# A change to a kernel

A Trainium2 kernel in raw Bass. Each change is traced through the code before it is run; then its result is given, and at the end why.

## The inputs

From the reference program:

~~~python
kernel_name = 'mk_vit_tower_d2_tok_img768_r4_309dd5'
~~~

The reference program's inputs, by name, type and shape:

~~~text
x: float32 [16, 3, 96, 96]
L0_tok_W: float32 [192, 768]
L0_tok_b: float32 [192]
L0_tok_pos_emb: float32 [36, 192]
L0_attn_Wq: float32 [192, 192]
L0_attn_Wk: float32 [192, 192]
L0_attn_Wv: float32 [192, 192]
L0_attn_Wo: float32 [192, 192]
L0_attn_gammas: float32 [3]
L0_attn_gn_weight: float32 [192]
L0_attn_gn_bias: float32 [192]
L0_ffn_router_w: float32 [192, 8]
L0_ffn_wi: float32 [8, 192, 768]
L0_ffn_wo: float32 [8, 768, 192]
L1_attn_Wq: float32 [192, 192]
L1_attn_bq: float32 [192]
L1_attn_Wk: float32 [192, 192]
L1_attn_bk: float32 [192]
L1_attn_Wv: float32 [192, 192]
L1_attn_bv: float32 [192]
L1_attn_Wo: float32 [192, 192]
L1_attn_bo: float32 [192]
L1_attn_rel_emb: float32 [65, 16]
L1_ffn_Wg: float32 [192, 4]
L1_ffn_bg: float32 [4]
L1_ffn_Wge: float32 [4, 192, 8]
L1_ffn_bge: float32 [4, 8]
L1_ffn_W1: float32 [32, 192, 768]
L1_ffn_b1: float32 [32, 768]
L1_ffn_W2: float32 [32, 768, 192]
L1_ffn_b2: float32 [32, 192]
~~~

## The kernel

This version passes the check below. Parts that the changes do not touch are left out, as marked.

~~~python
from contextlib import ExitStack
import numpy as np
import concourse.bass as bass
from concourse import mybir
F32 = mybir.dt.float32
F32R = mybir.dt.float32r
BF16 = mybir.dt.bfloat16
I32 = mybir.dt.int32
U32 = mybir.dt.uint32
ALU = mybir.AluOpType
ACT = mybir.ActivationFunctionType
AX_X = mybir.AxisListType.X
NI, NCH, IMG, PATCH = 16, 3, 96, 16
L = (IMG // PATCH) ** 2
FLAT = NCH * PATCH * PATCH
KF = FLAT // 128
TOK = NI * L
NT = -(-TOK // 128)
NP = NT * 128
LAST = TOK - (NT - 1) * 128
D = 192
CC, CP = 2, 96
# ... lines 23 to 25 left out
E = (8, 32)
G, GE = 4, 8
NPAIR = NI // 2
TR = 3 * L
UW = 4 * TR
U = (2, 8)
HALF = TOK // 2
# ... lines 33 to 38 stand in the diff
def constants():
    p = np.arange(128)
# ... lines 41 to 66 left out
def vit_tower(nc, A, out):
    with ExitStack() as ctx:
        def sb(name, shape, dt=F32):
            return ctx.enter_context(nc.sbuf_tensor(name, shape, dt))
        def sem(name):
# ... lines 72 to 77 stand in the diff
        patches = early[:, 0:KF * NP].rearrange("p (k n) -> p k n", k=KF)
        tok_w = early[:, KF * NP:].rearrange("p (k n) -> p k n", k=KF)
        qrel = early[:, 0:NT * 12 * W_REL].rearrange("p (t w) -> p t w", t=NT)
        posb = sb("posb", [128, NT, D])
        tok_b = sb("tok_b", [128, D])
        h = sb("h", [128, NT, D])
        stats = sb("stats", [128, NT, 6])
# ... lines 85 to 89 left out
        xT = sb("xT", [CP, CC, NP])
        wq, wk, wv, wo = [[sb(f"w{n}{l}", [CP, CC, D]) for l in range(2)] for n in "qkvo"]
# ... lines 92 to 97 left out
        gnb = sb("gnb", [CP, CC])
        zero_col = sb("zero_col", [128, 1])
# ... lines 100 to 106 stand in the diff
        top = sb("top", [128, 2, 12])
        psumm = sb("psumm", [128, 8, 12])
# ... lines 109 to 111 left out
        ctxT = sb("ctxT", [CP, CC, NP])
# ... lines 113 to 115 left out
        gsum = sb("gsum", [CP, CC, NI])
        gvar = sb("gvar", [CP, CC, NI])
        gstd = sb("gstd", [CP, CC, NI])
        grs = sb("grs", [CP, CC, NI])
        gscale = sb("gscale", [CP, CC, NI])
        emb_rev = sb("emb_rev", [CP, 6, W_REL])
# ... lines 122 to 127 stand in the diff
        RW = 5
        logit = sb("logit", [128, NT * RW, 8])
        pick = [sb(f"pick{n}", [128, NT * RW, 8]) for n in range(2)]
        rank8 = sb("rank8", [128, NT * RW, 8])
        best = [sb(f"best{n}", [128, NT * RW]) for n in range(2)]
        first = sb("first", [128, NT * RW])
        gate = [sb(f"gate{n}", [128, NT * RW]) for n in range(4)]
        gated = sb("gated", [128, NT * RW, 8])
        comb = sb("comb", [128, NT, 32])
        crest = sb("crest", [128, NT, 32])
# ... lines 138 to 151 stand in the diff
        b2all = sb("b2all", [32, D])
        w1 = sb("w1", [CP, 2, CC, M])
# ... lines 154 to 162 left out
        yw = sb("yw", [128, 2, 2, D], F32R)
        selT = sb("selT", [128, 2, NP], F32R)
        ps = ctx.enter_context(nc.psum_tensor("ps", [128, 8, 512], F32))
        def cst(name, rows=128):
            at, n = WHERE[name]
            return table[0:rows, at:at + n]
        ident = cst("ident")
# ... lines 170 to 176 stand in the diff
        s_pad = sem("pads_zeroed")
        s_posb = sem("pos_plus_bias")
        s_emb = sem("embedding_in_psum")
        s_hemb = sem("embedding_read")
        s_step = [sem(f"vector_step{n}") for n in range(5)]
        s_lnvar = sem("ln_variance")
        s_lnstd = sem("ln_deviation")
        s_xn = sem("normed_rows")
        s_xtp = sem("normed_in_psum")
        s_xt = sem("normed_columns")
        s_gam = sem("gammas_loaded")
        s_pow = sem("powers_ready")
        s_powst = sem("powers_stored")
        s_decay = sem("decay_loaded")
# ... lines 191 to 200 stand in the diff
        s_gq = sem("squared")
        s_gv = sem("group_variance")
        s_gd = sem("group_deviation")
        s_gn = sem("group_normed")
        s_rp = sem("rel_in_psum")
        s_rs = sem("rel_rows_ready")
# ... lines 207 to 210 left out
        (s_rows, s_lp, s_rx, s_re, s_mask, s_rank, s_jcol, s_jrow, s_jobs, s_cbp, s_cbt, s_acc, s_hp, s_hd,
         s_sel, s_inf, s_idx, s_xgp, s_xg, s_yp, s_yw, s_done) = [
            [sem(f"{n}{l}") for l in range(2)] for n in (
# ... lines 214 to 217 left out
                "outputs_ready", "sums_complete")]
# ... lines 219 to 225 stand in the diff
        chunked = "(c p) n -> p c n"
        def key_slot(l, co, n, hh):
            hk = 6 if l else 3
# ... lines 229 to 244 stand in the diff
            sp.dma_start(table[:], A["table"]).then_inc(s_table, 16)
            sp.dma_start(gam[:], A["L0_attn_gammas"].partition_broadcast(L)).then_inc(s_gam, 16)
            for w, n in ((wq, "WqT0"), (wk, "WkT0"), (wv, "WvT0"), (wo, "WoT0")):
                sp.dma_start(w[0][:], A[n].rearrange(chunked, p=CP)).then_inc(s_attw[0], 16)
            for b, n in ((gnw, "L0_attn_gn_weight"), (gnb, "L0_attn_gn_bias")):
                sp.dma_start(b[:], A[n]).then_inc(s_attw[0], 16)
# ... lines 251 to 264 left out
            for k in range(6):
                sp.dma_start(emb_rev[16 * k:16 * k + 16, k, :], A["emb_rev"]).then_inc(s_attw[1], 16)
            sp.dma_start(wr[1][:, :, 0:G], A["L1_ffn_Wg"].rearrange(chunked, p=CP)).then_inc(s_rtw[1], 16)
            for g in range(G):
                sp.dma_start(wr[1][:, :, G + GE * g:G + GE * (g + 1)], A["L1_ffn_Wge"][g].rearrange(chunked, p=CP)).then_inc(s_rtw[1], 16)
            sp.dma_start(rbias[:, 0:G], A["L1_ffn_bg"].partition_broadcast(128)).then_inc(s_rtw[1], 16)
# ... lines 271 to 276 stand in the diff
                def load(j, s, e, first=False):
                    if not first:
                        sp.wait_ge(s_hp[l], j * 2 - 2)
                    sp.dma_start(w1[:, s], W1d[l][bass.ds(e, 1)].rearrange("e (c p) m -> p (e c) m", p=CP)).then_inc(s_w1[l][s], 16)
# ... lines 281 to 293 stand in the diff
            sp.wait_ge(s_rst, 16 * NT)
            for b in range(NI):
                sheared = bass.AP(rel_dram, L * b * 12 * W_REL + L - 1, [[12 * W_REL - 1, L], [W_REL, 12], [1, L]])
# ... lines 297 to 303 stand in the diff
            sp.wait_ge(s_powst, 16)
# ... lines 305 to 307 left out
        def _(pool):
# ... lines 309 to 319 left out
            )):
                if n:
                    pool.wait_ge(s_pad, n)
                pool.memset(pad, 0.0).then_inc(s_pad, 1)
            pool.wait_ge(s_pad, 10)
            pool.wait_ge(s_posld, 48)
            pool.tensor_tensor(posb[:], posb[:], view(tok_b[:], [[0, NT], [1, D]]), ALU.add).then_inc(s_posb, 1)
# ... lines 327 to 332 stand in the diff
            def gathers(l):
                pool.wait_ge(s_rows[l], 16)
                def gather(j, s):
                    pool.wait_ge(s_idx[l], j + 1)
                    pool.sem_inc(s_asked[l], 1)
                    pool.indirect_dma_start(xg[:, s, :], None, rows_dram[l],
                                            bass.IndirectOffsetOnAxis(idx[:, s:s + 1], 0)).then_inc(s_gat[l][s], 16)
                pairs = job_count(pool, l)
                for s in range(2):
                    gather(s, s)
# ... lines 343 to 360 stand in the diff
            gathers(1)
        @block.scalar
        def _(act):
# ... lines 364 to 367 left out
            def norm(k):
                act.wait_ge(s_lnvar, k + 1)
                act.activation(std[:], vare[:], ACT.Sqrt).then_inc(s_lnstd, 1)
                for t in range(NT):
                    n = NT * k + t
                    act.wait_ge(s_xtp, n + 1)
                    act.activation(xT[:, :, t * 128:(t + 1) * 128],
                                   ps[0:CP, 6 + t % 2, 0:256].rearrange("p (c n) -> p c n", c=CC),
                                   ACT.Identity).then_inc(s_xt, 1)
            def attention(l):
# ... lines 378 to 383 stand in the diff
                    act.activation(qT[:, co, n * HALF:(n + 1) * HALF], ps[0:CP, m, 0:HALF], ACT.Identity,
# ... lines 385 to 404 left out
                for u in range(U[l] + 3):
# ... lines 406 to 417 left out
                    if u >= 3:
                        for p in range((u - 3) * per, (u - 2) * per):
                            act.wait_ge(s_ctp[l], p + 1)
                            for c in range(CC):
                                src = view(ps[0:CP, 6 + p % 2, 128 * c:128 * c + 1], [[64, 2], [1, L]])
                                act.activation(ctxT[:, c, 72 * p:72 * p + 72].rearrange("p (i k) -> p i k", k=L), src,
# ... lines 424 to 431 stand in the diff
                if l == 0:
# ... lines 433 to 458 left out
                pairs = job_count(act, l)
# ... lines 460 to 479 left out
        def _(dve):
            stretch, steps = 0, 0
            def step(ins, before=0):
                nonlocal steps
                steps += 1
                ins.then_inc(s_step[stretch], 1)
                dve.wait_ge(s_step[stretch], before + steps)
# ... lines 487 to 498 left out
            while n < L - 1:
                m = min(n, L - 1 - n)
                step(dve.tensor_tensor(powers[:, :, at + n + 1:at + n + m + 1], powers[:, :, at + 1:at + m + 1],
                                       view(powers[:, :, at + n:at + n + 1], [[W_REL, 3], [0, m]]), ALU.mult))
# ... lines 503 to 516 stand in the diff
                dve.tensor_scalar(vare[:], mv[:, :, 1], LN_EPS, None, ALU.add).then_inc(s_lnvar, 1)
                dve.wait_ge(s_lnstd, k + 1)
                step(dve.reciprocal(rstd[:], std[:]))
                for t in range(NT):
                    dve.tensor_scalar(xn[:, t, :], h[:, t, :], mv[:, t, 0:1], rstd[:, t:t + 1], ALU.subtract, ALU.mult).then_inc(s_xn, 1)
            def attention(l):
                nu, per = U[l], NPAIR // U[l]
                hk = 6 if l else 3
                if l:
                    dve.wait_ge(s_attw[1], 16 * 14)
                    dve.tensor_tensor(bkm[:], view(bk[:], [[1, CC], [0, 6]]),
                                      cst("khead1", CP).rearrange("p (c h) -> p c h", c=CC), ALU.mult).then_inc(s_bkm, 1)
                for m in (0, 2):
                    co, n = m // 2, m % 2
                    dve.wait_ge(s_kp[l], m + 1)
                    for hh in range(hk):
                        mcol = WHERE[f"khead{l}"][0] + co * hk + hh
# ... lines 534 to 543 stand in the diff
                    dve.wait_ge(s_decay, 32)
                hw = D // H[l]
                for u in range(nu + 2):
# ... lines 547 to 567 left out
                    if u >= 2:
                        v = u - 2
                        dve.wait_ge(s_cp[l], v + 1)
                        if l:
                            dve.tensor_tensor(ctxr[:, v, :].rearrange("p (h n) -> p h n", n=hw),
                                              ps[:, 4 + v % 2, 0:D].rearrange("p (h n) -> p h n", n=hw),
                                              view(pinv[:, v], [[1, 12], [0, hw]]), ALU.mult).then_inc(s_cn[l], 1)
                        else:
                            for b in range(2):
                                ins = dve.tensor_tensor(
                                    ctxr[:, 4 * v + 2 * b:4 * v + 2 * b + 2, :].rearrange("p g (h n) -> p (g h) n", n=hw),
                                    ps[:, 4 + b, 0:2 * D].rearrange("p (h n) -> p h n", n=hw),
# ... lines 580 to 616 stand in the diff
                ne = E[l]
# ... lines 618 to 624 stand in the diff
                    step(dve.tensor_reduce(gate[0][:, 0:rows], pick[1][:, 0:rows], AX_X, ALU.add))
                    step(dve.reciprocal(gate[1][:, 0:rows], gate[0][:, 0:rows]))
# ... lines 627 to 629 left out
                else:
                    rows = NT * RW
# ... lines 632 to 641 stand in the diff
                    step(dve.scalar_tensor_tensor(out=logit[:].rearrange("p r e -> p (r e)"), in0=pick[0][:].rearrange("p r e -> p (r e)"),
                                                  scalar=LOWEST, in1=logit[:].rearrange("p r e -> p (r e)"), op0=ALU.mult, op1=ALU.add))
                    choose(logit[:], 8, rows, 1)
                    dve.tensor_tensor(gate[0][:], best[1][:], best[0][:], ALU.subtract).then_inc(s_rx[1], 1)
# ... lines 646 to 663 left out
            def list_jobs(l):
# ... lines 665 to 698 stand in the diff
                    dve.tensor_tensor(sel[:, s], view(mine, [[32, NT], [0, 128]]), view(slots, [[0, NT], [1, 128]]),
                                      ALU.is_equal).then_inc(s_sel[l], 1)
                def slots_of(j, s, extra=0):
                    dve.wait_ge(s_inf[l], j + 1)
# ... lines 703 to 712 stand in the diff
                    for s in range(2):
                        j = i * 2 + s
                        step(dve.tensor_copy(cur[:, s, :], nxt[:, s, :]), i * per)
                        dve.tensor_scalar(selT[:, s, :], cst("count")[:, 0:NP], cur[:, s, 0:1], None, ALU.is_equal)
# ... lines 717 to 721 left out
                        dve.scalar_tensor_tensor(out=yw[:, s, 1], in0=y, scalar=w, in1=yw[:, s, 0].bitcast(F32),
                                                 op0=ALU.mult, op1=ALU.subtract).then_inc(s_yw[l], 1)
# ... lines 724 to 742 stand in the diff
            experts(0)
# ... lines 744 to 748 left out
        def _(pe):
# ... lines 750 to 763 stand in the diff
                hk = 6 if l else 3
                pe.wait_ge(s_attw[l], 16 * (14 if l else 6))
                def project(w, bank, co, n):
                    for ci in range(CC):
# ... lines 768 to 777 stand in the diff
                        if r >= 2:
                            pe.wait_ge(s_rs, r - 1)
                        mm(ps[:, 4 + r % 2, 0:6 * W_REL], qT[:, c, t * 128:(t + 1) * 128],
                           emb_rev[:].rearrange("p h w -> p (h w)")).then_inc(s_rp, 1)
# ... lines 782 to 797 stand in the diff
                    if u >= 2:
# ... lines 799 to 810 left out
                def turn_probs(u):
# ... lines 812 to 814 left out
                    for g in range(4):
                        ins = pe.transpose(ps[0:TR, 2 + u % 2, 128 * g:128 * g + 128], prob[:, u % 2, TR * g:TR * g + TR], ident)
# ... lines 817 to 822 stand in the diff
                        pe.wait_ge(s_cn[l], u)
# ... lines 824 to 831 left out
                def turn_context(u):
                    pe.wait_ge(s_cn[l], u + 1)
                    for p in range(u * per, (u + 1) * per):
                        if p >= 2:
                            pe.wait_ge(s_ct[l], 2 * (p - 1))
# ... lines 837 to 843 stand in the diff
                    if 1 <= u <= nu:
# ... lines 845 to 847 left out
                    if u >= 3:
# ... lines 849 to 855 stand in the diff
                                ins = mm(ps[0:CP, 7, NI * d:NI * d + NI], same[:, c, d, :], gsum[:, c, :], c == 0, c == CC - 1)
                        ins.then_inc(s_gp, 1)
                    pe.wait_ge(s_gn, CC)
                else:
                    pe.wait_ge(s_ct[l], CC * NPAIR)
                for t in range(NT):
                    if t >= 2:
                        pe.wait_ge(s_or[l], t - 1)
                    for ci in range(CC):
                        ins = mm(ps[:, t % 2, 0:D], ctxT[:, ci, t * 128:(t + 1) * 128], wo[l][:, ci, :], ci == 0, ci == CC - 1)
# ... lines 866 to 878 stand in the diff
                        mm(ps[:, 6, ne * t:ne * t + ne], upto_bf[:] if r == t else ones_bf[:], mask_bf[:, r, 0:ne], r == 0, r == t)
# ... lines 880 to 887 left out
                for t in range(NT):
# ... lines 889 to 891 left out
                    else:
# ... lines 893 to 899 stand in the diff
                    for t in range(NT):
                        ins = mm(ps[:, 7, 8 * s:8 * s + 5], sel[:, s, t, :], info[:, s, t, :], t == 0, t == NT - 1)
                    ins.then_inc(s_inf[l], 1)
                def turn(i, s):
                    pe.wait_ge(s_gat[l][s], i * 16 + 16)
# ... lines 905 to 908 left out
                def first(i, j, s):
# ... lines 910 to 924 left out
                def scatter(j, s):
                    pe.wait_ge(s_yw[l], j + 2)
                    for t in range(NT):
                        for part in range(2):
# ... lines 929 to 937 stand in the diff
                        j = i * 2 + s
# ... lines 939 to 943 left out
                scatter(pairs * 2 - 1, 1).then_inc(s_done[l], 1)
                pe.wait_ge(s_gat[l][1], pairs * 16 + 16)
# ... lines 946 to 960 stand in the diff
            norm(1)
# ... lines 962 to 992 left out
~~~

## The check

Each version is built for the chip and then run in the instruction-level simulator with its race detector on. The run must end, and the outputs must be finite and agree with the reference within bounds. A version can fail by a data race, a semaphore race, a deadlock, NaN or inf, wrong values, a read of memory that it has not written, or a refusal by the build. The simulator fills memory that was never written with NaN and refuses most reads of bytes that still belong to an earlier tile.

## Change 1, to the kernel above

~~~diff
--- before.py
+++ after.py
@@ -33,6 +33,8 @@
 W_REL = 2 * L - 1
 MAX_REL = 32
 NCHUNK = NT
+MOST_JOBS = 50
+JOBS = 64
 LN_EPS = 1e-5
 GN_EPS = 1e-5
 LOWEST = -3.0e38
@@ -72,6 +74,7 @@
             return ctx.enter_context(nc.semaphore(name))
         rows_dram = [nc.dram_tensor(f"rows{l}", (NP, D), F32).ap() for l in range(2)]
         rel_dram = nc.dram_tensor("reltab", (NP, H[1] * W_REL), F32)
+        value_dram = [nc.dram_tensor(f"values{l}", (NP, D), F32) for l in range(2)]
         decay_dram = nc.dram_tensor("decaytab", (L, H[0] * W_REL), F32)
         table = sb("table", [128, TABLE.shape[1]])
         early = sb("early", [128, KF * (NP + D)])
@@ -100,7 +103,7 @@
         spare = sb("spare", [128, 16])
         qT = sb("qT", [CP, CC, NP])
         kblk = sb("kblk", [CP, CC, NI * 6 * L])
-        xT3 = sb("xT3", [CP, 2, CC, 2, TR])
+        vrow = sb("vrow", [128, NT, D])
         vblk = sb("vblk", [TR, NI, D])
         score = sb("score", [128, 2, UW])
         prob = sb("prob", [128, 2, UW])
@@ -122,6 +125,7 @@
         rel = sb("rel", [128, NPAIR, UW])
         ones_bf = sb("ones_bf", [128, 128], BF16)
         upto_bf = sb("upto_bf", [128, 128], BF16)
+        ident_bf = sb("ident_bf", [128, JOBS], BF16)
         zero_bf = sb("zero_bf", [128, 512], BF16)
         wr = [sb("wr0", [CP, CC, E[0]]), sb("wr1", [CP, CC, G + E[1]])]
         rbias = sb("rbias", [128, G + E[1]])
@@ -138,14 +142,13 @@
         mask_bf = sb("mask_bf", [128, NT, 32], BF16)
         wparts = sb("wparts", [128, NT, 32, 3], BF16)
         pos = sb("pos", [128, NT, 32])
-        count = sb("count", [128, 32])
+        over = sb("over", [128, 32, NCHUNK])
         nchunk = sb("nchunk", [128, 32])
         ends = sb("ends", [128, 32])
-        before = sb("before", [128, 32])
-        begun = sb("begun", [128, 32])
-        job_e = sb("job_e", [128, 2])
+        before = sb("before", [128, 2, 32])
+        job_e = sb("job_e", [128, 2], BF16)
         job_t = sb("job_t", [128, 2])
-        jobs = sb("jobs", [1, 256], I32)
+        jobs = sb("jobs", [1, 2 * JOBS], I32)
         njobs = sb("njobs", [1, 1], I32)
         combT = sb("combT", [32, NP])
         b1all = sb("b1all", [128, 32, MC])
@@ -170,7 +173,7 @@
         def view(ap, dims, offset=0):
             return bass.AP(ap.tensor, ap.offset + offset, [list(ap.ap[0])] + [list(d) for d in dims])
         s_table = sem("table_loaded")
-        s_patch = sem("patches_loaded")
+        s_patch = [sem(f"patches_loaded{k}") for k in range(KF)]
         s_posld = sem("pos_loaded")
         s_attw = [sem("attn0_weights_loaded"), sem("attn1_weights_loaded")]
         s_rtw = [sem("router0_loaded"), sem("router1_loaded")]
@@ -191,10 +194,11 @@
         s_qp, s_q, s_kp, s_kv, s_ka, s_vp, s_vv, s_sp, s_sr, s_sh, s_ex, s_sum, s_ptp, s_pt, s_cp, s_cn, s_ctp, s_ct, s_op, s_or = [
             [sem(f"{n}{l}") for l in range(2)] for n in (
                 "queries_in_psum", "queries_ready", "keys_in_psum", "keys_by_vector", "keys_by_scalar",
-                "values_in_psum", "values_ready", "scores_in_psum", "scores_read", "scores_shifted",
+                "values_masked_pool", "values_masked", "scores_in_psum", "scores_read", "scores_shifted",
                 "exp_ready", "sums_ready", "probsT_in_psum", "probsT_ready", "context_in_psum",
                 "context_ready", "contextT_in_psum", "contextT_ready", "projected", "projected_read")]
-        s_tri = [sem(f"columns_tripled{l}") for l in range(2)]
+        s_vtp, s_vtr = [[sem(f"{n}{l}") for l in range(2)] for n in ("value_rows_in_psum", "value_rows_ready")]
+        s_vst, s_vld = [[sem(f"{n}{l}") for l in range(2)] for n in ("values_stored", "values_loaded")]
         s_gs = sem("group_sums")
         s_gp = sem("group_sums_in_psum")
         s_gc = sem("centred")
@@ -219,7 +223,7 @@
         s_w1, s_w2, s_gat = [[[sem(f"{n}{l}_{s}") for s in range(2)] for l in range(2)]
                              for n in ("w1_loaded", "w2_loaded", "rows_gathered")]
         s_asked = [sem(f"gather_asked{l}") for l in range(2)]
-        s_out = sem("output_ready")
+        s_hmoe = [sem(f"experts_added{l}") for l in range(2)]
         s_stored = sem("output_stored")
         W1d = [A["L0_ffn_wi"], A["L1_ffn_W1"]]
         W2d = [A["L0_ffn_wo"], A["L1_ffn_W2"]]
@@ -229,16 +233,15 @@
             return view(kblk[:, co, 0:1], [[hk * L, NI // 2], [1, L]], (n * NI // 2 * hk + hh) * L)
         def job_count(eng, l):
             eng.wait_ge(s_jobs[l], 1)
-            return eng.snap((eng.value_load(njobs[0:1, 0:1], min_val=1, max_val=64) + 1) // 2)
+            return eng.snap((eng.value_load(njobs[0:1, 0:1], min_val=1, max_val=MOST_JOBS) + 1) // 2)
         def job_expert(eng, l, j):
             return eng.value_load(jobs[0:1, bass.ds(j, 1)], min_val=0, max_val=E[l] - 1)
         block = ctx.enter_context(nc.Block())
         @block.sync
         def _(sp):
-            for half in range(2):
-                k = slice(half * KF // 2, (half + 1) * KF // 2)
-                sp.dma_start(patches[:, k, 0:TOK], A["patchesT"].rearrange("(k p) n -> p k n", p=128)[:, k]).then_inc(s_patch, 16)
-                sp.dma_start(tok_w[:, k, :], A["tok_WT"].rearrange("(k p) n -> p k n", p=128)[:, k]).then_inc(s_patch, 16)
+            for k in range(KF):
+                sp.dma_start(patches[:, k, 0:TOK], A["patchesT"][128 * k:128 * k + 128]).then_inc(s_patch[k], 16)
+                sp.dma_start(tok_w[:, k, :], A["tok_WT"][128 * k:128 * k + 128]).then_inc(s_patch[k], 16)
             sp.dma_start(posb[:, 0:NT - 1, :], A["pos"][0:(NT - 1) * 128].rearrange("(t p) n -> p t n", p=128)).then_inc(s_posld, 16)
             sp.dma_start(posb[0:LAST, NT - 1, :], A["pos"][(NT - 1) * 128:TOK]).then_inc(s_posld, 16)
             sp.dma_start(tok_b[:], A["L0_tok_b"].partition_broadcast(128)).then_inc(s_posld, 16)
@@ -271,6 +274,13 @@
             sp.dma_start(rbias[:, G:], A["L1_ffn_bge"].rearrange("g e -> (g e)").partition_broadcast(128)).then_inc(s_rtw[1], 16)
             sp.dma_start(b1all[:], A["b1T"]).then_inc(s_rtw[1], 16)
             sp.dma_start(b2all[:], A["L1_ffn_b2"]).then_inc(s_rtw[1], 16)
+            def values(l):
+                sp.wait_ge(s_vtr[l], NT)
+                sp.dma_start(value_dram[l].ap().rearrange("(t p) n -> p t n", p=128), vrow[:]).then_inc(s_vst[l], 16)
+                sp.wait_ge(s_vst[l], 16)
+                for r in range(3):
+                    by_image = bass.AP(value_dram[l], 0, [[D, L], [L * D, NI], [1, D]])
+                    sp.dma_start(vblk[r * L:(r + 1) * L], by_image).then_inc(s_vld[l], 16)
             def experts(l):
                 sp.wait_ge(s_xn, NT * (2 * l + 2))
                 sp.dma_start(rows_dram[l].rearrange("(t p) n -> p t n", p=128), xn[:]).then_inc(s_rows[l], 16)
@@ -281,13 +291,18 @@
                     if not first:
                         sp.wait_ge(s_yp[l], j - 1)
                     sp.dma_start(w2[:, s], W2d[l][bass.ds(e, 1)].rearrange("e (c p) m -> p (e c) m", p=128)).then_inc(s_w2[l][s], 16)
+                sp.wait_ge(s_jobs[l], 1)
+                load(0, 0, job_expert(sp, l, 0), first=True)
+                e = job_expert(sp, l, 1)
+                sp.wait_ge(s_gat[l][0], 16)
+                load(1, 1, e, first=True)
                 pairs = job_count(sp, l)
-                for s in range(2):
-                    load(s, s, job_expert(sp, l, s), first=True)
                 with sp.Fori(0, pairs) as i:
                     for s in range(2):
                         load(i * 2 + s + 2, s, job_expert(sp, l, i * 2 + s + 2))
+            values(0)
             experts(0)
+            values(1)
             for t in range(NT):
                 sp.wait_ge(s_rs, 2 * t + 2)
                 sp.dma_start(rel_dram.ap()[t * 128:(t + 1) * 128], qrel[:, t, :]).then_inc(s_rst, 16)
@@ -297,7 +312,7 @@
                 sp.dma_start(rel[64 * (b % 2):64 * (b % 2) + L, b // 2, :].rearrange("p (h k) -> p h k", k=L),
                              sheared).then_inc(s_rel, 16)
             experts(1)
-            sp.wait_ge(s_out, 1)
+            sp.wait_ge(s_hmoe[1], 3)
             sp.dma_start(out[0:(NT - 1) * 128].rearrange("(t p) n -> p t n", p=128), h[:, 0:NT - 1, :]).then_inc(s_stored, 16)
             sp.dma_start(out[(NT - 1) * 128:TOK], h[0:LAST, NT - 1, :]).then_inc(s_stored, 16)
             sp.wait_ge(s_stored, 32)
@@ -327,6 +342,7 @@
             pool.wait_ge(s_table, 16)
             pool.tensor_copy(ones_bf[:], cst("ones")).then_inc(s_pad, 1)
             pool.tensor_copy(upto_bf[:], cst("upto")).then_inc(s_pad, 1)
+            pool.tensor_copy(ident_bf[:], ident[:, 0:JOBS]).then_inc(s_pad, 1)
             for s in range(2):
                 pool.tensor_copy(info[:, s, :, 0], view(cst("row1"), [[0, NT]])).then_inc(s_pad, 1)
                 pool.tensor_copy(info[:, s, :, 1], cst("tile")).then_inc(s_pad, 1)
@@ -343,18 +359,14 @@
                 with pool.Fori(0, pairs) as i:
                     for s in range(2):
                         gather(i * 2 + s + 2, s)
-            def triple(l):
-                pool.wait_ge(s_xt, NT * (2 * l + 1))
-                for p in range(NPAIR):
-                    if p >= 2:
-                        pool.wait_ge(s_vp[l], p - 1)
-                    for i in range(2):
-                        b = 2 * p + i
-                        pool.tensor_copy(xT3[:, p % 2, :, i, :].rearrange("p c (r k) -> p c r k", r=3),
-                                         view(xT[:, 0, L * b:L * b + L], [[NP, CC], [0, 3], [1, L]])).then_inc(s_tri[l], 1)
-            triple(0)
+            def mask_values(l):
+                pool.wait_ge(s_vld[l], 16 * 3)
+                pool.wait_ge(s_table, 16)
+                half = vblk[:, NI // 2:NI, :]
+                pool.tensor_tensor(half, half, view(cst(f"vhead{l}", TR), [[0, NI // 2], [1, D]]), ALU.mult).then_inc(s_vp[l], 1)
+            mask_values(0)
             gathers(0)
-            triple(1)
+            mask_values(1)
             pool.wait_ge(s_attw[1], 16 * 14)
             pool.wait_ge(s_xn, NT * 3)
             pool.tensor_tensor(h[:], h[:], view(bo[:], [[0, NT], [1, D]]), ALU.add).then_inc(s_hbo, 1)
@@ -378,6 +390,9 @@
                 act.wait_ge(s_pad, 6)
                 if l:
                     act.wait_ge(s_attw[1], 16 * 14)
+                for t in range(NT):
+                    act.wait_ge(s_vtp[l], t + 1)
+                    act.activation(vrow[:, t, :], ps[:, 4 + t % 2, 0:D], ACT.Identity).then_inc(s_vtr[l], 1)
                 for m in range(4):
                     co, n = m // 2, m % 2
                     act.wait_ge(s_qp[l], m + 1)
@@ -424,8 +439,9 @@
                                                ACT.Identity, bias=bv[:, c:c + 1] if l else zero_col[0:CP]).then_inc(s_ct[l], 1)
                 if l == 0:
                     table_for(ACT.Sqrt)
-                    act.wait_ge(s_gc, 1)
-                    act.activation(kblk[:, :, 0:TOK], ctxT[:, :, 0:TOK], ACT.Square).then_inc(s_gq, 1)
+                    for c in range(CC):
+                        act.wait_ge(s_gc, c + 1)
+                        act.activation(kblk[:, c, 0:TOK], ctxT[:, c, 0:TOK], ACT.Square).then_inc(s_gq, 1)
                     act.wait_ge(s_gv, 1)
                     act.activation(gstd[:], gvar[:], ACT.Sqrt).then_inc(s_gd, 1)
             def experts(l):
@@ -503,14 +519,16 @@
                 n += m
             dve.tensor_scalar(powers[:], powers[:], 0.125, None, ALU.mult).then_inc(s_pow, 1)
             dve.wait_ge(s_posb, 1)
-            for t in range(NT):
-                dve.wait_ge(s_emb, t + 1)
-                dve.tensor_tensor(h[:, t, :], ps[:, t % 2, 0:D], posb[:, t, :], ALU.add).then_inc(s_hemb, 1)
-            dve.wait_ge(s_hemb, NT)
+            def embed():
+                for t in range(NT + 1):
+                    if t < NT:
+                        dve.wait_ge(s_emb, t + 1)
+                        dve.tensor_tensor(h[:, t, :], ps[:, t, 0:D], posb[:, t, :], ALU.add).then_inc(s_hemb, 1)
+                    if t:
+                        dve.wait_ge(s_hemb, t)
+                        ins = dve.bn_stats(stats[:, t - 1, :], h[:, t - 1, :])
+                step(ins)
             def norm(k):
-                for t in range(NT):
-                    ins = dve.bn_stats(stats[:, t, :], h[:, t, :])
-                step(ins)
                 for t in range(NT):
                     ins = dve.bn_aggr(mv[:, t, :], stats[:, t, :])
                 step(ins)
@@ -534,10 +552,9 @@
                         src = ps[0:CP, m, 0:HALF].rearrange("p (b k) -> p b k", k=L)
                         dve.tensor_scalar(key_slot(l, co, n, hh), src, bk[:, co:co + 1] if l else 0.0,
                                           table[0:CP, mcol:mcol + 1], ALU.add, ALU.mult).then_inc(s_kv[l], 1)
-                for p in range(NPAIR):
-                    dve.wait_ge(s_vp[l], p + 1)
-                    dve.tensor_tensor(vblk[:, 2 * p:2 * p + 2, :], ps[0:TR, 4 + p % 2, 0:2 * D].rearrange("p (i n) -> p i n", i=2),
-                                      view(cst(f"vhead{l}", TR), [[0, 2], [1, D]]), ALU.mult).then_inc(s_vv[l], 1)
+                dve.wait_ge(s_vld[l], 16 * 3)
+                half = vblk[:, 0:NI // 2, :]
+                dve.tensor_tensor(half, half, view(cst(f"vhead{l}", TR), [[0, NI // 2], [1, D]]), ALU.mult).then_inc(s_vv[l], 1)
                 if l:
                     dve.wait_ge(s_rel, 16 * NI)
                 else:
@@ -580,37 +597,48 @@
                                     view(pinv[:, v], [[1, 6], [0, hw]], 6 * b), ALU.mult)
                             ins.then_inc(s_cn[l], 1)
                 if l == 0:
-                    dve.wait_ge(s_ct[0], 2 * NPAIR)
                     c4 = ctxT[:, :, 0:TOK].rearrange("p c (b k) -> p c b k", k=L)
-                    spread = [[NI, CC], [1, NI], [0, L]]
-                    dve.tensor_reduce(gsum[:], c4, AX_X, ALU.add).then_inc(s_gs, 1)
+                    q4 = kblk[:, :, 0:TOK].rearrange("p c (b k) -> p c b k", k=L)
+                    spread = [[1, NI], [0, L]]
+                    for half in range(2):
+                        dve.wait_ge(s_ct[0], NPAIR * (half + 1))
+                        b = slice(half * NI // 2, (half + 1) * NI // 2)
+                        dve.tensor_reduce(gsum[:, :, b], c4[:, :, b], AX_X, ALU.add).then_inc(s_gs, 1)
                     dve.wait_ge(s_gp, 1)
                     step(dve.tensor_scalar(gvar[:], ps[0:CP, 7, 0:CC * NI].rearrange("p (c b) -> p c b", c=CC),
                                            1.0 / (64 * L), None, ALU.mult))
-                    dve.tensor_tensor(c4, c4, view(gvar[:], spread), ALU.subtract).then_inc(s_gc, 1)
-                    dve.wait_ge(s_gq, 1)
-                    dve.tensor_reduce(gsum[:], kblk[:, :, 0:TOK].rearrange("p c (b k) -> p c b k", k=L), AX_X, ALU.add).then_inc(s_gs, 1)
+                    for c in range(CC):
+                        dve.tensor_tensor(c4[:, c], c4[:, c], view(gvar[:, c], spread), ALU.subtract).then_inc(s_gc, 1)
+                    for c in range(CC):
+                        dve.wait_ge(s_gq, c + 1)
+                        dve.tensor_reduce(gsum[:, c], q4[:, c], AX_X, ALU.add).then_inc(s_gs, 1)
                     dve.wait_ge(s_gp, 2)
                     dve.tensor_scalar(gvar[:], ps[0:CP, 7, 0:CC * NI].rearrange("p (c b) -> p c b", c=CC),
                                       1.0 / (64 * L), GN_EPS, ALU.mult, ALU.add).then_inc(s_gv, 1)
                     dve.wait_ge(s_gd, 1)
                     step(dve.reciprocal(grs[:], gstd[:]))
                     step(dve.tensor_tensor(gscale[:], grs[:], view(gnw[:], [[1, CC], [0, NI]]), ALU.mult))
-                    step(dve.tensor_tensor(c4, c4, view(gscale[:], spread), ALU.mult))
+                    for c in range(CC):
+                        ins = dve.tensor_tensor(c4[:, c], c4[:, c], view(gscale[:, c], spread), ALU.mult)
+                    step(ins)
                     for c in range(CC):
                         dve.tensor_scalar(ctxT[:, c, 0:TOK], ctxT[:, c, 0:TOK], gnb[:, c:c + 1], None, ALU.add).then_inc(s_gn, 1)
                 else:
                     dve.wait_ge(s_hbo, 1)
-                for t in range(NT):
-                    dve.wait_ge(s_op[l], t + 1)
-                    dve.tensor_tensor(h[:, t, :], ps[:, t % 2, 0:D], h[:, t, :], ALU.add).then_inc(s_or[l], 1)
-                dve.wait_ge(s_or[l], NT)
+                for t in range(NT + 1):
+                    if t < NT:
+                        dve.wait_ge(s_op[l], t + 1)
+                        dve.tensor_tensor(h[:, t, :], ps[:, t % 2, 0:D], h[:, t, :], ALU.add).then_inc(s_or[l], 1)
+                    if t:
+                        dve.wait_ge(s_or[l], t)
+                        ins = dve.bn_stats(stats[:, t - 1, :], h[:, t - 1, :])
+                step(ins)
             def choose(x, n, rows, which):
                 step(dve.tensor_reduce(best[which][:, 0:rows], x, AX_X, ALU.max))
                 b = view(best[which][:], [[1, rows], [0, 8]])
                 step(dve.tensor_tensor(rank8[:, 0:rows], x, b, ALU.is_equal))
-                step(dve.tensor_scalar(rank8[:, 0:rows], rank8[:, 0:rows], -8.0, None, ALU.mult))
-                step(dve.tensor_tensor(rank8[:, 0:rows], rank8[:, 0:rows], view(cst("eight"), [[0, rows], [1, 8]]), ALU.add))
+                step(dve.scalar_tensor_tensor(out=rank8[:, 0:rows], in0=rank8[:, 0:rows], scalar=-8.0,
+                                              in1=view(cst("eight"), [[0, rows], [1, 8]]), op0=ALU.mult, op1=ALU.add))
                 step(dve.tensor_reduce(first[:, 0:rows], rank8[:, 0:rows], AX_X, ALU.min))
                 step(dve.tensor_tensor(pick[which][:, 0:rows], rank8[:, 0:rows], view(first[:], [[1, rows], [0, 8]]), ALU.is_equal))
             def route(l):
@@ -618,7 +646,7 @@
                 dve.wait_ge(s_lp[l], 1)
                 if l == 0:
                     rows = NT
-                    step(dve.tensor_copy(logit[:, 0:rows, :], ps[:, 7, 0:8 * NT].rearrange("p (t e) -> p t e", e=8)))
+                    step(dve.tensor_copy(logit[:, 0:rows, :], ps[:, 5, 0:8 * NT].rearrange("p (t e) -> p t e", e=8)))
                     step(dve.tensor_reduce(best[0][:, 0:rows], logit[:, 0:rows, :], AX_X, ALU.max))
                     dve.tensor_tensor(pick[0][:, 0:rows], logit[:, 0:rows], view(best[0][:], [[1, rows], [0, 8]]), ALU.subtract).then_inc(s_rx[0], 1)
                     dve.wait_ge(s_re[0], 1)
@@ -632,10 +660,10 @@
                     dve.wait_ge(s_rtw[1], 16 * 9)
                     step(dve.memset(logit[:], LOWEST))
                     l4 = logit[:].rearrange("p (t r) e -> p t r e", r=RW)
-                    step(dve.tensor_tensor(l4[:, :, 0, 0:G], ps[:, 7, 0:36 * NT].rearrange("p (t e) -> p t e", t=NT)[:, :, 0:G],
+                    step(dve.tensor_tensor(l4[:, :, 0, 0:G], ps[:, 5, 0:36 * NT].rearrange("p (t e) -> p t e", t=NT)[:, :, 0:G],
                                            view(rbias[:], [[0, NT], [1, G]]), ALU.add))
                     for t in range(NT):
-                        ins = dve.tensor_tensor(l4[:, t, 1:RW, :], ps[:, 7, 36 * t + G:36 * t + 36].rearrange("p (g e) -> p g e", e=GE),
+                        ins = dve.tensor_tensor(l4[:, t, 1:RW, :], ps[:, 5, 36 * t + G:36 * t + 36].rearrange("p (g e) -> p g e", e=GE),
                                                 rbias[:, G:].rearrange("p (g e) -> p g e", e=GE), ALU.add)
                     step(ins)
                     choose(logit[:], 8, rows, 0)
@@ -665,34 +693,29 @@
                 ne = E[l]
                 dve.wait_ge(s_rank[l], 1)
                 step(dve.tensor_tensor(pos[:, :, 0:ne], ps[:, 6, 0:NT * ne].rearrange("p (t e) -> p t e", t=NT), mask_bf[:, :, 0:ne], ALU.mult))
-                step(dve.tensor_copy(count[:, 0:ne], ps[:, 6, NT * ne:(NT + 1) * ne]))
-                step(dve.tensor_scalar(nchunk[:, 0:ne], count[:, 0:ne], 0.0, None, ALU.is_gt))
-                for c in range(1, NCHUNK):
-                    step(dve.scalar_tensor_tensor(out=nchunk[:, 0:ne], in0=count[:, 0:ne], scalar=128.0 * c, in1=nchunk[:, 0:ne],
-                                                  op0=ALU.is_gt, op1=ALU.add))
+                step(dve.tensor_tensor(over[:, 0:ne, :], view(ps[:, 6, NT * ne:NT * ne + 1], [[1, ne], [0, NCHUNK]]),
+                                       view(cst("tile"), [[0, ne], [1, NCHUNK]]), ALU.is_gt))
+                step(dve.tensor_reduce(nchunk[:, 0:ne], over[:, 0:ne, :], AX_X, ALU.add))
                 step(dve.tensor_tensor_scan(ends[:, 0:ne], cst("ones")[:, 0:ne], nchunk[:, 0:ne], 0.0, ALU.mult, ALU.add))
-                step(dve.tensor_scalar(before[:, 0:ne], ends[:, 0:ne], cst("row"), None, ALU.is_le))
-                step(dve.tensor_tensor(begun[:, 0:ne], before[:, 0:ne], nchunk[:, 0:ne], ALU.mult))
-                step(dve.tensor_reduce(job_t[:, 0:1], before[:, 0:ne], AX_X, ALU.add))
-                step(dve.tensor_reduce(job_t[:, 1:2], begun[:, 0:ne], AX_X, ALU.add))
-                step(dve.tensor_scalar(job_e[:, 0:1], job_t[:, 0:1], float(ne - 1), None, ALU.min))
+                step(dve.tensor_scalar(before[:, 0, 0:ne], ends[:, 0:ne], cst("row"), None, ALU.is_le))
+                step(dve.tensor_tensor(before[:, 1, 0:ne], before[:, 0, 0:ne], nchunk[:, 0:ne], ALU.mult))
+                step(dve.tensor_reduce(job_t[:], before[:, :, 0:ne], AX_X, ALU.add))
+                dve.tensor_scalar(job_e[:, 0:1], job_t[:, 0:1], float(ne - 1), None, ALU.min)
                 step(dve.tensor_tensor(job_t[:, 1:2], cst("row"), job_t[:, 1:2], ALU.subtract))
-                step(dve.scalar_tensor_tensor(out=job_t[:, 1:2], in0=before[:, ne - 1:ne], scalar=float(NCHUNK), in1=job_t[:, 1:2],
+                step(dve.scalar_tensor_tensor(out=job_t[:, 1:2], in0=before[:, 0, ne - 1:ne], scalar=float(NCHUNK), in1=job_t[:, 1:2],
                                               op0=ALU.mult, op1=ALU.add))
                 dve.tensor_scalar(job_e[:, 1:2], job_t[:, 1:2], float(NCHUNK), 128.0, ALU.min, ALU.mult).then_inc(s_jcol[l], 1)
                 dve.wait_ge(s_jrow[l], 1)
                 step(dve.tensor_copy(njobs[:], ends[0:1, ne - 1:ne]))
-                dve.tensor_copy(jobs[:], ps[0:1, 7, 256:512]).then_inc(s_jobs[l], 1)
+                dve.tensor_copy(jobs[:], ps[0:1, 7, 256:256 + 2 * JOBS]).then_inc(s_jobs[l], 1)
             def experts(l):
-                ne = E[l]
-                dve.wait_ge(s_pad, 16)
+                dve.memset(yw[:, 1].bitcast(F32), 0.0).then_inc(s_yw[l], 1)
+                dve.wait_ge(s_pad, 17)
                 route(l)
                 list_jobs(l)
-                dve.memset(yw[:, 1].bitcast(F32), 0.0).then_inc(s_yw[l], 1)
-                pairs = job_count(dve, l)
                 def select(j, s):
                     e = job_expert(dve, l, j)
-                    c = dve.value_load(jobs[0:1, bass.ds(j + 128, 1)], min_val=0, max_val=128 * NCHUNK)
+                    c = dve.value_load(jobs[0:1, bass.ds(j + JOBS, 1)], min_val=0, max_val=128 * NCHUNK)
                     dve.tensor_copy(info[:, s, :, 2:5], wparts[:, :, bass.ds(e, 1), :].rearrange("p t e w -> p t (e w)"))
                     mine = pos[:, :, bass.ds(e, 1)].rearrange("p t e -> p (t e)")
                     slots = table[:, bass.ds(c + WHERE["count"][0], 128)]
@@ -703,10 +726,12 @@
                     dve.tensor_reduce(nxt[:, s, 1:2], ps[:, 7, 8 * s + 2:8 * s + 5], AX_X, ALU.add)
                     step(dve.tensor_reduce(nxt[:, s, 0:1], ps[:, 7, 8 * s:8 * s + 2], AX_X, ALU.add), extra)
                     dve.tensor_scalar(idx[:, s:s + 1], nxt[:, s, 0:1], -1.0, 0.0, ALU.add, ALU.max).then_inc(s_idx[l], 1)
-                for s in range(2):
-                    select(s, s)
-                    slots_of(s, s)
+                select(0, 0)
+                select(1, 1)
+                slots_of(0, 0)
+                slots_of(1, 1)
                 select(2, 0)
+                pairs = job_count(dve, l)
                 next_stretch()
                 per = 2 * 3
                 with dve.Fori(0, pairs) as i:
@@ -724,19 +749,17 @@
                 assert steps == per
                 next_stretch()
                 dve.wait_ge(s_done[l], 1)
+                for b in range(3):
+                    tiles = range(2 * b, min(2 * b + 2, NT))
+                    dve.tensor_tensor(h[:, tiles[0]:tiles[-1] + 1, :], ps[:, b, 0:len(tiles) * D].rearrange("p (t n) -> p t n", n=D),
+                                      h[:, tiles[0]:tiles[-1] + 1, :], ALU.add).then_inc(s_hmoe[l], 1)
+                    if l == 0:
+                        dve.wait_ge(s_hmoe[l], b + 1)
+                        for t in tiles:
+                            ins = dve.bn_stats(stats[:, t, :], h[:, t, :])
                 if l == 0:
-                    for b in range(3):
-                        n = 2 if b < 2 else 1
-                        ins = dve.tensor_tensor(h[:, 2 * b:2 * b + n, :], ps[:, b, 0:n * D].rearrange("p (t n) -> p t n", t=n),
-                                                h[:, 2 * b:2 * b + n, :], ALU.add)
-                    ins.then_inc(s_hemb, 1)
-                    dve.wait_ge(s_hemb, NT + 1)
-                else:
-                    for b in range(3):
-                        n = 2 if b < 2 else 1
-                        ins = dve.tensor_tensor(h[:, 2 * b:2 * b + n, :], ps[:, b, 0:n * D].rearrange("p (t n) -> p t n", t=n),
-                                                h[:, 2 * b:2 * b + n, :], ALU.add)
-                    ins.then_inc(s_out, 1)
+                    step(ins)
+            embed()
             norm(0)
             attention(0)
             norm(1)
@@ -750,14 +773,27 @@
             def mm(o, a, b, start=True, stop=True):
                 return pe.matmul(o, a, b, start=start, stop=stop, skip_group_check=True)
             def norm(k):
+                l = k // 2
+                nl = G + E[1] if l else E[0]
+                def logits(t):
+                    pe.wait_ge(s_xt, NT * k + t + 1)
+                    for ci in range(CC):
+                        ins = mm(ps[:, 5, nl * t:nl * t + nl], xT[:, ci, t * 128:(t + 1) * 128], wr[l][:, ci, :], ci == 0, ci == CC - 1)
+                    return ins
+                if k % 2:
+                    pe.wait_ge(s_rtw[l], 16 * (9 if l else 1))
                 for t in range(NT):
                     n = NT * k + t
+                    if t and k % 2:
+                        logits(t - 1)
                     pe.wait_ge(s_xn, n + 1)
                     if t >= 2:
                         pe.wait_ge(s_xt, n - 1)
                     for c in range(CC):
                         ins = pe.transpose(ps[0:CP, 6 + t % 2, 128 * c:128 * c + 128], xn[:, t, CP * c:CP * c + CP], ident)
                     ins.then_inc(s_xtp, 1)
+                if k % 2:
+                    logits(NT - 1).then_inc(s_lp[l], 1)
                 pe.wait_ge(s_xt, NT * (k + 1))
             def attention(l):
                 nu, per = U[l], NPAIR // U[l]
@@ -768,10 +804,17 @@
                         ins = mm(ps[0:CP, bank, 0:HALF], w[l][:, ci, CP * co:CP * co + CP], xT[:, ci, n * HALF:(n + 1) * HALF],
                                  ci == 0, ci == CC - 1)
                     return ins
+                for t in range(NT):
+                    if t >= 2:
+                        pe.wait_ge(s_vtr[l], t - 1)
+                    for ci in range(CC):
+                        ins = mm(ps[:, 4 + t % 2, 0:D], xT[:, ci, t * 128:(t + 1) * 128], wv[l][:, ci, :], ci == 0, ci == CC - 1)
+                    ins.then_inc(s_vtp[l], 1)
                 for m in range(4):
                     project(wq, m, m // 2, m % 2).then_inc(s_qp[l], 1)
                 if l:
                     pe.wait_ge(s_q[l], 4)
+                    pe.wait_ge(s_vtr[l], NT)
                     pe.wait_ge(s_pad, 5)
                     for r in range(CC * NT):
                         t, c = r // CC, r % CC
@@ -782,16 +825,6 @@
                 for m in range(4):
                     pe.wait_ge(s_q[l], m + 1)
                     project(wk, m, m // 2, m % 2).then_inc(s_kp[l], 1)
-                if l:
-                    pe.wait_ge(s_rs, CC * NT)
-                for p in range(NPAIR):
-                    if p >= 2:
-                        pe.wait_ge(s_vv[l], p - 1)
-                    pe.wait_ge(s_tri[l], 2 * (p + 1))
-                    for i in range(2):
-                        for ci in range(CC):
-                            ins = mm(ps[0:TR, 4 + p % 2, D * i:D * i + D], xT3[:, p % 2, ci, i, :], wv[l][:, ci, :], ci == 0, ci == CC - 1)
-                    ins.then_inc(s_vp[l], 1)
                 pe.wait_ge(s_kv[l], 2 * hk)
                 pe.wait_ge(s_ka[l], 2 * hk)
                 def scores(u):
@@ -817,6 +850,10 @@
                     ins.then_inc(s_ptp[l], 1)
                 def context(u):
                     pe.wait_ge(s_pt[l], u + 1)
+                    if u == 0:
+                        pe.wait_ge(s_vv[l], 1)
+                    if u == nu // 2:
+                        pe.wait_ge(s_vp[l], 1)
                     if l and u >= 2:
                         pe.wait_ge(s_cn[l], u - 1)
                     if not l and u >= 1:
@@ -837,7 +874,6 @@
                         for c in range(CC):
                             ins = pe.transpose(ps[0:CP, 6 + p % 2, 128 * c:128 * c + 128], ctxr[:, p, CP * c:CP * c + CP], ident)
                         ins.then_inc(s_ctp[l], 1)
-                pe.wait_ge(s_vv[l], NPAIR)
                 for u in range(nu + 3):
                     if u < nu:
                         scores(u)
@@ -849,7 +885,7 @@
                         turn_context(u - 3)
                 if l == 0:
                     for r in range(2):
-                        pe.wait_ge(s_gs, r + 1)
+                        pe.wait_ge(s_gs, 2 * r + 2)
                         same = cst("same", CP).rearrange("p (c d n) -> p c d n", c=CC, d=CC)
                         for d in range(CC):
                             for c in range(CC):
@@ -866,13 +902,7 @@
                     ins.then_inc(s_op[l], 1)
             def experts(l):
                 ne = E[l]
-                nl = G + ne if l else ne
-                pe.wait_ge(s_pad, 16)
-                pe.wait_ge(s_rtw[l], 16 * (9 if l else 1))
-                for t in range(NT):
-                    for ci in range(CC):
-                        ins = mm(ps[:, 7, nl * t:nl * t + nl], xT[:, ci, t * 128:(t + 1) * 128], wr[l][:, ci, :], ci == 0, ci == CC - 1)
-                ins.then_inc(s_lp[l], 1)
+                pe.wait_ge(s_pad, 17)
                 pe.wait_ge(s_mask[l], 1)
                 for t in range(NT):
                     for r in range(t + 1):
@@ -893,7 +923,7 @@
                         ins = mm(o, zero_bf[:, 0:128], zero_bf[:, 0:D], t % 2 == 0, False)
                 pe.wait_ge(s_jcol[l], 1)
                 for c in range(2):
-                    ins = mm(ps[0:1, 7, 256 + 128 * c:384 + 128 * c], job_e[:, c:c + 1], ident)
+                    ins = mm(ps[0:1, 7, 256 + JOBS * c:256 + JOBS * (c + 1)], job_e[:, c:c + 1], ident_bf[:])
                 ins.then_inc(s_jrow[l], 1)
                 def slots(j, s):
                     pe.wait_ge(s_sel[l], j + 1)
@@ -929,9 +959,11 @@
                             ins = mm(ps[:, t // 2, D * (t % 2):D * (t % 2) + D], selT[:, s, 128 * t:128 * t + 128],
                                      yw[:, s, part], False, False)
                     return ins
+                pe.wait_ge(s_jobs[l], 1)
+                slots(0, 0)
+                pe.wait_ge(s_idx[l], 1)
+                slots(1, 1)
                 pairs = job_count(pe, l)
-                for s in range(2):
-                    slots(s, s)
                 turn(0, 0)
                 with pe.Fori(0, pairs) as i:
                     for s in range(2):
@@ -946,15 +978,14 @@
                 for q in (s_w1[l], s_w2[l]):
                     for s in range(2):
                         pe.wait_ge(q[s], pairs * 16 + 16)
-            pe.wait_ge(s_patch, 64)
             pe.wait_ge(s_pad, 2)
             pe.wait_ge(s_step[0], 1)
-            for t in range(NT):
-                if t >= 2:
-                    pe.wait_ge(s_hemb, t - 1)
-                for k in range(KF):
-                    ins = mm(ps[:, t % 2, 0:D], patches[:, k, t * 128:(t + 1) * 128], tok_w[:, k, :], k == 0, k == KF - 1)
-                ins.then_inc(s_emb, 1)
+            for k in range(KF):
+                pe.wait_ge(s_patch[k], 32)
+                for t in range(NT):
+                    ins = mm(ps[:, t, 0:D], patches[:, k, t * 128:(t + 1) * 128], tok_w[:, k, :], k == 0, k == KF - 1)
+                    if k == KF - 1:
+                        ins.then_inc(s_emb, 1)
             pe.wait_ge(s_table, 16)
             norm(0)
             attention(0)
~~~

### Trace

1. Hunks in order.
- Constants: `MOST_JOBS = 50`, `JOBS = 64`.
- DRAM: `value_dram`. SBUF: `vrow` for `xT3`, plus `ident_bf`, `over`, a two-plane `before`, a bf16 `job_e`, and `jobs` cut to 128 entries.
- Semaphores: `s_patch` per k; `s_vtp, s_vtr, s_vst, s_vld, s_hmoe` added; `s_tri, s_out` dropped; `s_vp, s_vv` reused.
- SP: patch loads per k, `values(l)`, first expert loads reordered, output waits on `s_hmoe[1]`.
- Pool: one more `s_pad` copy; `mask_values` for `triple`.
- ACT: copies value rows from banks 4/5; squares per c.
- DVE: `embed`, `bn_stats` interleaved with adds, half masking of `vblk`, group norm in halves and by c, `choose` fused, logits read from bank 5, job list rewritten, `yw` memset moved up, `job_count` moved below the first selects.
- PE: logits inside `norm`, value rows in banks 4/5, mask waits in `context`, bf16 job transpose, slots before `job_count`, k-outer embedding in banks 0 to 4.

2. Space. `xT3` gave 2·2·2·108·4 = 3456 B and `vrow` takes 5·192·4 = 3840 B. `over` adds 640 B, `before`/`begun`/`count` net no growth, and `jobs` shrinks by 512 B. Growth is small.

3. Embedding. Does the k-outer order mix groups? Each t owns bank t (0..4), so k=0 sets start once per bank. The `s_emb` increments come at k=5, in t order, and DVE waits for t+1. At t=4 DVE reads bank 4; PE's next bank 4 write is in attention(0), after `s_xn` from norm(0), which follows `embed`. Closed. The padding side is unchanged, with `s_pad` ≥ 2 kept.

4. Value rows. PE writes bank 4+t%2 for t=0..4 and at t≥2 waits `s_vtr` ≥ t-1, so t=2 needs tile 0 read and t=4 needs tile 2 read. ACT writes `vrow`; SP waits `s_vtr` ≥ 5, stores, waits `s_vst` ≥ 16, then loads three copies of 36 partitions. DVE and Pool both wait for 48 and mask images 0..7 and 8..15. `context(0)` waits `s_vv`; `context(nu//2)` waits `s_vp`. With layer 0 (nu=2, per=4), u=1 is the first to read images 8..15. For layer 1 (nu=8, per=1), u=4 reads images 8 and 9. Closed. SP's wait for `s_vst` respects the rule in the Trainium skill's "DMA: Bandwidth & Descriptors" that a DMA reading another's output needs its completion semaphore.

5. Layer 1 relative rows use banks 4/5 after `pe.wait_ge(s_vtr[l], NT)`. The dropped `s_rs` wait before the values: is bank 4 later overwritten early? Context writes need probabilities, which need `s_rel`; SP issues the rel loads only after `s_rs` reaches 10. Closed.

6. Group norm. `s_ct` rises 2 per pair; ≥ 8 covers pairs 0..3, images 0..7, and 16 covers the rest. `s_gs` gets 2 increments, then 2 more; PE waits 2 and 4. The squares wait c+1 of `s_gc`, the sums c+1 of `s_gq`. `gsum` is rewritten after `s_gp` ≥ 1. Closed.

7. Logits in bank 5. PE issues them in norm(1) and norm(3), whose transposes use banks 6/7, and each waits `s_xt` for its tile. Layer 1 columns reach 36·5 = 180. The context data in bank 5 were read before `s_cn`, which precedes the projection. Start flags clear bits only, and every tile's group is complete before the next starts. Closed.

8. Job arithmetic. Token index is row1 plus tile minus 1, so `cst("tile")` holds 128t; `over` compares the count with 0,128,...,512, and the sum gives the chunks. It has one PSUM tensor input. `before[:, :, 0:ne]` reduces to two columns as `job_t[:]` wants. Values up to 31 and up to 640 = 5·128 are exact in bf16. The row has 64 jobs; with at most 50 jobs, i ≤ 24, so PE/SP look-ahead reaches 51 and one further step stays below 64; offset index stays below 128. `s_pad` becomes 10+2+1+4 = 17, as waited. The lines that set how many experts a token takes are left out.

9. First slots. PE waits `s_jobs` ≥ 1 before rewriting bank 7, then `s_idx` ≥ 1 before `slots(1,1)`, so DVE has read the first result. DVE order select 0, select 1, slots_of 0, slots_of 1, select 2 matches: `select(2,0)` rewrites `info[:,0]` after `s_inf` ≥ 1. No cycle: SP's load 1 waits for gather 0, which needs only `s_idx` 1 and `s_rows`. Closed.

10. Who waits for `jobs` before reading it? The writer is `dve.tensor_copy(jobs[:], ps[0:1, 7, 256:256 + 2 * JOBS]).then_inc(s_jobs[l], 1)`, the last instruction of `list_jobs`, issued without `step` and with no wait behind it. In the old code the next reader on DVE came after `pairs = job_count(dve, l)`, whose first line is `eng.wait_ge(s_jobs[l], 1)`. Now that call stands after `select(2, 0)`.

11. Following DVE in the new version: `list_jobs(l)`, then `select(0, 0)`, whose first line is `e = job_expert(dve, l, j)`, i.e. `eng.value_load(jobs[0:1, bass.ds(j, 1)], ...)`, then a second load at `jobs[64]`. Neither helper waits. Only definitions stand between them, and the hunk prints that part contiguously. The `step` on `njobs` precedes the `jobs` copy, so its wait says nothing about `jobs`. The other engines are covered: SP and PE gained explicit `s_jobs` waits, and Pool calls `job_count` before it gathers.

12. Does same-engine order close it? The load puts a value in a register of the sequencer. "PSUM — Partial Sum Buffer" in the Trainium skill says a sequencer instruction waits only for earlier instructions to be dispatched, not complete; the Vector page also says a same-engine read after write needs a semaphore. The copy still has a PSUM read and SBUF write ahead when the load runs. So the load of `jobs[0]` and the write of `jobs` are unordered in both layers. In layer 0 the bytes were also never written before.

13. Remaining. `yw` memset before `route(1)`: PE's layer 0 scatters ended at `s_done[0]`, which DVE waited for. The output waits `s_hmoe[1]` ≥ 3, the three adds. Both close.

14. Weighing: the one open item is the DVE register load of `jobs` with no wait on `s_jobs`. It does not depend on the schedule, since no edge exists at all. With the race detector on, the forecast is an unordered write and read of `jobs` on the first `select(0, 0)` of layer 0; an unwritten read ranks second.

Verdict before the run: it fails with a data race (chance of passing: 8 in 100).

### Result

The version failed with a data race.

~~~text
RaceCondition: Single-core race (core 0)
READ(jobs) without proper synchronization with prior op WRITE(jobs) which is DVE instruction #126, but this READ is only synchronized with DVE instructions through #125.
Prior Instruction I-1221 : DVE TensorCopy wait:S[vector_step0]>=51 out=[dt.int32@jobs_set:[[128, 1], [1, 128]]] in=[dt.float32@ps_set+3840:[[4096, 1], [1, 128]]]  update:S[jobs_ready0]++1
Current Instruction I-1223 : DVE TensorLoad out=[R[DVE_tmp_load_jobs_1222]] in=[dt.int32@jobs_set:[[128, 1], [1, 1]]] 
~~~

## Trying a fix

Steps 10 to 12 found it: I-1221, DVE instruction #126, writes `jobs` and raises `jobs_ready0`, while the load I-1223 in `select(0, 0)` is synchronized only through #125. DVE needs its own `s_jobs[l]` wait before that load, like those SP and PE gained.

~~~diff
--- before.py
+++ after.py
@@ -727,4 +727,5 @@
                     step(dve.tensor_reduce(nxt[:, s, 0:1], ps[:, 7, 8 * s:8 * s + 2], AX_X, ALU.add), extra)
                     dve.tensor_scalar(idx[:, s:s + 1], nxt[:, s, 0:1], -1.0, 0.0, ALU.add, ALU.max).then_inc(s_idx[l], 1)
+                dve.wait_ge(s_jobs[l], 1)
                 select(0, 0)
                 select(1, 1)
~~~

The wait stands directly behind `list_jobs(l)`, so the copy into `jobs` has completed before any DVE register load in either layer. It needs only an increment from an instruction already issued on DVE, so it adds no cycle, no step count and no space. `job_count` can stay after `select(2, 0)`. The remaining risk is a second fault that the early stop hid in the value path, the group norm or the expert loop. Chance of passing: 80 in 100.

The patched version passed the check.

The run confirms the forecast: with DVE's wait in place no second fault shows in the value path, group norm or expert loop; a pass proves no hunk singly, and the patched version was not run on a chip. The patch cures the race with one wait per layer. It keeps every part of the change and only orders DVE's register loads behind the `jobs` copy, as correctness requires.

## Why change 1 failed

The rule, that a load on the writer's own engine needs synchronization with the writer's completion, comes from the message; the Trainium skill's Vector page supports it. Before the change, `eng.wait_ge(s_jobs[l], 1)` inside `job_count(dve, l)` stood ahead of the first `select`. As its PSUM page says the sequencer waits only for dispatch, a chip could take a stale expert number or offset.

The trace in hindsight. Steps 10 to 12 decided it, and they hold on the missing wait.

Two side remarks are false. Step 9 says that gather 0 needs only `s_idx` 1 and `s_rows`; Pool also calls `job_count(pool, l)` first, so it needs `s_jobs` too, as step 11 itself notes. The extra wait makes no cycle, since DVE posts `s_jobs` before its first select. Step 11 says that the hunk prints the part from `list_jobs(l)` to `select(0, 0)` contiguously; a few lines of `select` and `slots_of` lie between two hunks and are printed in the kernel listing instead.

Recounted: `s_pad` 10+2+1+4 = 17; `xT3` 3456 B against `vrow` 3840 B; `s_ct` 8 and 16; PE/SP look-ahead 51 with i ≤ 24.

Step 3's remark on `s_pad` and padding, and step 5's on context writes, rest partly on left-out lines. Step 8 took the contents of `cst("tile")` by inference and left the bound of 50 jobs unproved. The patched version changes none of these. Its pass shows no fault in them, or in the closings of steps 3 to 9 and 13, for the checked run in the simulator only. Step 14's second symptom, an unwritten read, did not come first.

To carry over. When a helper that hides a semaphore wait, such as `job_count`, is moved later in an engine's stream, check every read and write it used to cover, including register loads on the engine that wrote the data, for another wait that covers the earlier access's completion.
